# A change to a kernel

A Trainium2 kernel in raw Bass for eight cores. Each change is traced through the code before it is run; then its result is given, and at the end why.

## The inputs

From the reference program:

~~~python
kernel_name = 'mk_adaln_d1_jaxref_1024_bcaef6'
def setup_inputs(seed: int = 0):
    np.random.seed(seed)
    _w = jnp.asarray
    def _L0_attn_setup():
        import jax, jax.numpy as jnp
        import numpy as np
        B, S, H = (8, 1024, 1024)
        HEADS = 8
        HD = H // HEADS
        LAMBDA_INIT = 0.8
        LN_EPS = 1e-05
        key = jax.random.key(seed)
        ks = jax.random.split(key, 16)
        xavier = float(np.sqrt(6.0 / (H + H)))
        inp = {'hidden_states': jax.random.normal(ks[0], (B, S, H), dtype=jnp.float32), 'Wq': jax.random.uniform(ks[1], (H, H), jnp.float32, -xavier, xavier), 'bq': jnp.zeros((H,), jnp.float32), 'Wk': jax.random.uniform(ks[2], (H, H), jnp.float32, -xavier, xavier), 'bk': jnp.zeros((H,), jnp.float32), 'Wv': jax.random.uniform(ks[3], (H, H), jnp.float32, -xavier, xavier), 'bv': jnp.zeros((H,), jnp.float32), 'Wo': jax.random.uniform(ks[4], (H, H), jnp.float32, -xavier, xavier), 'bo': jnp.zeros((H,), jnp.float32), 'lambda_q1': 0.02 * jax.random.normal(ks[5], (HD,), jnp.float32), 'lambda_k1': 0.02 * jax.random.normal(ks[6], (HD,), jnp.float32), 'lambda_q2': 0.02 * jax.random.normal(ks[7], (HD,), jnp.float32), 'lambda_k2': 0.02 * jax.random.normal(ks[8], (HD,), jnp.float32), 'ln_w': jnp.ones((H,), jnp.float32), 'ln_b': jnp.zeros((H,), jnp.float32)}
        return inp
    _L0_attn_in = _L0_attn_setup()
    def _L0_ffn_setup():
        import jax, jax.numpy as jnp
        import numpy as np
        N_EMBD = 1024
        N_STATE = 4096
        key = jax.random.key(seed)
        k_x, k_w1, k_b1, k_w2, k_b2 = jax.random.split(key, 5)
        x = jax.random.normal(k_x, (4, 2048, N_EMBD), dtype=jnp.float32)
        w1 = jax.random.normal(k_w1, (N_EMBD, N_STATE), dtype=jnp.float32) * (1.0 / np.sqrt(N_EMBD))
        b1 = jax.random.normal(k_b1, (N_STATE,), dtype=jnp.float32) * 0.02
        w2 = jax.random.normal(k_w2, (N_STATE, N_EMBD), dtype=jnp.float32) * (1.0 / np.sqrt(N_STATE))
        b2 = jax.random.normal(k_b2, (N_EMBD,), dtype=jnp.float32) * 0.02
        return {'x': x, 'w1': w1, 'b1': b1, 'w2': w2, 'b2': b2}
    _L0_ffn_in = _L0_ffn_setup()
    _L0_c = _w((lambda *s: np.random.randn(*s).astype(np.float32) * 0.05)(8, 1024))
    _L0_wmod = _w((lambda *s: np.random.randn(*s).astype(np.float32) * 0.05)(1024, 6 * 1024) * (1024 ** -0.5))
    _d = {
        "L0_attn_hidden_states": _L0_attn_in["hidden_states"],
        "L0_attn_Wq": _L0_attn_in["Wq"],
        "L0_attn_bq": _L0_attn_in["bq"],
        "L0_attn_Wk": _L0_attn_in["Wk"],
        "L0_attn_bk": _L0_attn_in["bk"],
        "L0_attn_Wv": _L0_attn_in["Wv"],
        "L0_attn_bv": _L0_attn_in["bv"],
        "L0_attn_Wo": _L0_attn_in["Wo"],
        "L0_attn_bo": _L0_attn_in["bo"],
        "L0_attn_lambda_q1": _L0_attn_in["lambda_q1"],
        "L0_attn_lambda_k1": _L0_attn_in["lambda_k1"],
        "L0_attn_lambda_q2": _L0_attn_in["lambda_q2"],
        "L0_attn_lambda_k2": _L0_attn_in["lambda_k2"],
        "L0_attn_ln_w": _L0_attn_in["ln_w"],
        "L0_attn_ln_b": _L0_attn_in["ln_b"],
        "L0_ffn_w1": _L0_ffn_in["w1"],
        "L0_ffn_b1": _L0_ffn_in["b1"],
        "L0_ffn_w2": _L0_ffn_in["w2"],
        "L0_ffn_b2": _L0_ffn_in["b2"],
        "L0_c": _L0_c,
        "L0_wmod": _L0_wmod,
    }
    _x0 = _d["L0_attn_hidden_states"]
    _d["L0_attn_hidden_states"] = jax.random.normal(jax.random.fold_in(jax.random.key(seed), 1), (8, 4096, 1024), dtype=_x0.dtype)
    del _x0
    return _d
~~~

## The kernel

This version passes the check below. Parts that the changes do not touch are left out, as marked.

~~~python
import itertools
import numpy as np
from contextlib import ExitStack
import concourse.bass as bass
import concourse.mybir as mybir
from concourse.bass_utils import run_bass_kernel_spmd
F32 = mybir.dt.float32
BF16 = mybir.dt.bfloat16
AF = mybir.ActivationFunctionType
ALU = mybir.AluOpType
AXX = mybir.AxisListType.X
B, S, H, HEADS, HD, FF = 8, 4096, 1024, 8, 128, 4096
NT = S // 128
KT = H // 128
MT = FF // 128
CW = 512
NC = S // CW
QCW = 1024
NQC = S // QCW
NSEG = HEADS * NQC
NG = NSEG * NT
EPS = 1e-5
ISQ = float(1.0 / np.sqrt(HD))
LAMBDA_INIT = 0.8
OUT_SCALE = 1.0 - LAMBDA_INIT
NEG_HALF_LN_HD = float(-0.5 * np.log(HD))
R0 = 16512
RV = R0 + 65536
RW = RV + 33024
SL = [RW + 32768, RW + 49152, RW + 65536]
EX = SL[2] + 16384
AO = EX + 6144
SQ = AO + 4096
STG = SQ + 2048
CN = STG + 16384
C_C, C_BQ, C_BK, C_LNW, C_LNB, C_B1, C_L = 0, 8, 16, 24, 32, 40, 72
ORDER = [(h, qc) for h in range(6) for qc in range(NQC)]
ORDER += [(h, qc) for qc in range(NQC) for h in (6, 7)]
AVJ = [(0, 0), (0, 129), (0, 258), (1, 0), (1, 129), (1, 258), (2, 0), (2, 129)]
LAG = 3
class Waits:
    def __init__(self, engine):
        self.engine = engine
        self.passed = {}
    def wait_ge(self, sem, value):
        if self.passed.get(sem.name, 0) < value:
            self.engine.wait_ge(sem, value)
            self.passed[sem.name] = value
def use(atoms, after, before=()):
    return list(before), list(atoms), list(after)
def proj_use(h, c, w, after):
    return use([[("proj", h, c, w, kt)] for kt in range(KT)], [("proj_out", h, c, w)] + after)
def proj_uses(h, between):
    for c in range(NC):
        yield proj_use(h, c, 0, [] if c else [("square", h, c, 0)])
        if c:
            yield use([[("norm", h, c - 1)]], [("norm_out", h, c - 1), ("square", h, c, 0)])
        yield proj_use(h, c, 1, [("square", h, c, 1)])
        yield from between.get(c, ())
    yield use([[("norm", h, NC - 1)]], [("norm_out", h, NC - 1), ("bound_a", h)])
def bound_uses(h):
    yield use([[("bound_t", h)]], [("bound_t_out", h)])
    yield use([[("bound_b", h)]], [])
def mod2_use(j):
    load = [("mod2_load", j + 1)] if j < 7 else []
    atoms = [[("mod2", j, i, kt) for i in (i2, i2 + 1) for kt in range(KT)] for i2 in (0, 2)]
    return use(atoms, load + [("mod2_out", j)])
def head_uses(h):
    between = {1: [mod2_use(2 * h)], 5: [mod2_use(2 * h + 1)]} if h < 4 else {}
    if h >= 1:
        between[0] = bound_uses(h + 1)
    yield from proj_uses(h + 2, between)
def fold_uses():
    for ch in range(2):
        for i in range(2):
            yield use([[("wo_fold", ch, i, kt)] for kt in range(KT)],
                      [("wo_fold_out", ch, i, 0)] + [("later", ("wo_fold_out", ch, 1, n)) for n in range(1, KT)
                                             if i])
def tile_uses(t):
    def more(n, *steps):
        return list(steps) if t + n < NT else []
    def back(n, *steps):
        return list(steps) if t >= n else []
# ... lines 84 to 91 left out
FOLD_IT = 24 * NT + 14
TILE_IT = 26 * NT + 13
AT = {0: [("mod2_load", 0)], 24 * NT: [("wo_load",)],
# ... lines 95 to 103 left out
    def __init__(self, steps):
        self.steps, self.todo = steps, []
        self.atoms = self.after = None
        self.pause, self.credit, self.end = 0, 0.0, 0
    def give(self, uses, end):
        self.todo += uses
        self.end = end
    def left(self):
        return sum(len(a) for _, a, _ in self.todo) + len(self.atoms or ())
    def begin(self):
        before, self.atoms, self.after = self.todo.pop(0)
        self.atoms = list(self.atoms)
        self.steps.extend(before)
    def atom(self):
        self.steps.extend(self.atoms.pop(0))
        if not self.atoms:
            self.steps.extend(self.after)
            self.atoms = None
            self.pause = 2
# ... lines 123 to 141 left out
    def rest(self):
        while self.todo or self.atoms:
            if self.atoms is None:
                self.begin()
            self.atom()
        self.pause = 0
# ... lines 148 to 150 left out
    tiles = list(range(NT))
# ... lines 152 to 187 left out
        for _, atoms, after in tile_uses(t):
# ... lines 189 to 197 left out
USE_OF = {"proj": 4, "norm": 3, "bound_t": 2, "bound_b": 2, "mod2": 2, "wo_fold": 3, "wo": 3}
# ... lines 199 to 210 left out
        bank = next(cycle)
# ... lines 212 to 216 left out
def build_nc():
    nc = bass.Bass("TRN2", target_bir_lowering=False)
    def din(name, shape):
        return nc.dram_tensor(name, shape, F32, kind="ExternalInput").ap()
# ... lines 221 to 229 left out
    out_d = nc.dram_tensor("out", [S, H], F32, kind="ExternalOutput").ap()
    ao_scr = nc.dram_tensor("ao_scr", [S, H], BF16, kind="Internal").ap()
    x1_scr = nc.dram_tensor("x1_scr", [S, H], F32, kind="Internal").ap()
    g_scr = nc.dram_tensor("g_scr", [2, H], F32, kind="Internal").ap()
    h2_scr = nc.dram_tensor("h2_scr", [S, H], BF16, kind="Internal").ap()
    w2b = nc.dram_tensor("w2b", [FF, H], BF16, kind="Internal").ap()
    root = ExitStack()
    def at(name, n, dt, off, parts=128):
        return nc.alloc_sbuf_tensor_at(name, [parts, n], dt, offset=off)
# ... lines 239 to 259 left out
    sqA = [at("sqA%d" % i, CW, BF16, AO + 2048 + 1024 * i) for i in range(4)]
# ... lines 261 to 281 left out
    def const(name, n, dt):
        size = -(-n * (2 if dt == BF16 else 4) // 32) * 32
        t = at(name, n, dt, cn_off[0])
        cn_off[0] += size
        return t
    ident_b = const("ident_b", 128, BF16)
    p2m7 = const("p2m7", 128, F32)
# ... lines 289 to 297 left out
    nhl_c = const("nhl_c", 1, F32)
# ... lines 299 to 301 left out
    nk2 = [const("nk2_%d" % i, 2, BF16) for i in range(2)]
    bnd = [const("bnd%d" % i, 4, F32) for i in range(2)]
    bst = const("bst", 8 * 6, F32)
    mvA = [const("mvA%d" % i, 8, F32) for i in range(2)]
    rsA = [const("rsA%d" % i, 4, F32) for i in range(2)]
    nmA = [const("nmA%d" % i, 4, F32) for i in range(2)]
# ... lines 308 to 313 left out
    sc = [root.enter_context(nc.psum_tensor("sc%d" % i, [128, 1024], F32)) for i in range(2)]
    bk = [root.enter_context(nc.psum_tensor("bk%d" % i, [128, 512], F32)) for i in range(4)]
    def bank(i):
        if i < 4:
            return sc[i // 2][:, (i % 2) * 512:(i % 2 + 1) * 512]
        return bk[i - 4][:, :]
    def bank_bf(i):
        return bank(i).bitcast(BF16)
    def sem(name):
        return root.enter_context(nc.semaphore(name))
# ... lines 324 to 327 left out
    d_wv = [sem("d_wv%d" % i) for i in range(4)]
# ... lines 329 to 339 left out
    d_hf = [sem("d_hf%d" % i) for i in range(2)]
    d_xf = [sem("d_xf%d" % i) for i in range(4)]
    d_so = [sem("d_so%d" % i) for i in range(4)]
    s_const = sem("const")
    s_ident = sem("ident")
    p_start, v_start, a_start = sem("p_start"), sem("v_start"), sem("a_start")
    v_bn, v_mv, a_ln, a_rs, g_nm = (sem(n) for n in ("v_bn", "v_mv", "a_ln", "a_rs", "g_nm"))
    v_h, a_h = sem("v_h"), sem("a_h")
    p_T, v_hT, a_hT = sem("p_T"), sem("v_hT"), sem("a_hT")
    p_qk1, a_qk1, g_sq1, p_nm1 = (sem(n) for n in ("p_qk1", "a_qk1", "g_sq1", "p_nm1"))
    v_nk, p_bt = sem("v_nk"), sem("p_bt")
    v_wvc, p_v, v_v, g_ones = sem("v_wvc"), sem("p_v"), sem("v_v"), sem("g_ones")
    v_b0, v_b1, a_b2, p_b3, a_b4, v_b5 = (sem("bnd%d" % i) for i in range(6))
    p_sc, a_exp, p_av01, p_av, v_rec, v_av = (
        sem(n) for n in ("p_sc", "a_exp", "p_av01", "p_av", "v_rec", "v_av"))
    p_use, v_use, a_use = sem("p_use"), sem("v_use"), sem("a_use")
    v_sq, v_tg, v_gate, v_lnr, v_gab, v_ga = (
        sem(n) for n in ("v_sq", "v_tg", "v_gate", "v_lnr", "v_gab", "v_ga"))
# ... lines 358 to 362 left out
        sem(n) for n in ("v_hm", "g_gbb", "g_xb", "p_u", "a_u", "p_y", "v_y", "v_f"))
# ... lines 364 to 366 left out
    def done_pe(key):
        return uses[key][0] + 1
    def emptied(key):
        return use_sem[uses[key][2]], uses[key][3]
    last_proj = ("proj", 7, NC - 1, 1)
    def wait_x1(e, t):
        e.wait_ge(*emptied(("wo", t, 1)))
    def wait_hT(e, c, kt):
        if kt < 2:
            e.wait_ge(v_hT, c + 1)
        else:
            e.wait_ge(a_hT, 3 * c + kt // 2)
    def wait_h(e, t):
        c, i = t // 4, t % 4
        if i < 2:
            e.wait_ge(v_h, 2 * c + i + 1)
        else:
            e.wait_ge(a_h, 2 * c + i - 1)
    def wait_kq(e, h, what, c):
        if h < 2:
            e.wait_ge(a_qk1, 4 * c + 2 * h + what + 1)
        else:
            s, n = emptied(("proj", h, c, what))
            e.wait_ge(s, n)
    def wait_use(e, key):
        e.wait_ge(p_use, done_pe(key))
    def wait_bank(e, key):
        before = uses[key][4]
        b = uses[key][1]
        if before is not None:
            s, n = emptied(before)
            e.wait_ge(s, n)
        elif b == 7:
            e.wait_ge(a_b4, 2)
        else:
            e.wait_ge(a_exp, NG)
    wvv = wv_st[:, :].rearrange("p (k n) -> p k n", k=KT)
    Wvd = Wv_d[:, :].rearrange("(k p) n -> p k n", p=128)
    wm1v = wm1[:, :].rearrange("p (k n) -> p k n", k=KT)
    Wkqd = [d[:, :].rearrange("(k p) n -> p k n", p=128) for d in (Wk_d, Wq_d)]
    def seg_of(g):
        return ORDER[g // NT]
    def av_out(m, b):
        n = 3 if b < 2 else 2
        return n, bk[b][:, 0:129 * n].rearrange("p (j c) -> p j c", c=129)
    def tensor_program(tensor):
        pe = Waits(tensor)
        def mm(out, lhsT, rhs, start, stop):
            return tensor.matmul(out, lhsT, rhs, start=start, stop=stop, skip_group_check=True)
        pe.wait_ge(d_vec, 160)
        pe.wait_ge(s_ident, 1)
        mm(bank(7)[:, 0:76], rows[:, :], ident_f[0:76, 0:76], True, True).then_inc(p_start, 1)
        pe.wait_ge(v_start, 2)
        pe.wait_ge(s_const, 2)
        mm(bank(7)[:, 80:82], p2m7[:, :], lam4[:, 0:2], True, True).then_inc(p_start, 1)
        def transposes(c):
            pe.wait_ge(v_h, 2 * c + 2)
            pe.wait_ge(a_h, 2 * c + 2)
            for kp in range(4):
                b = kp
                if c and kp == 0:
                    pe.wait_ge(v_hT, c)
                elif c:
                    pe.wait_ge(a_hT, 3 * (c - 1) + kp)
                if b in (2, 3) and c > LAG + 1:
                    pe.wait_ge(v_v, 4 * (c - LAG - 1))
                for k2 in range(2):
                    kt = 2 * kp + k2
                    for i in range(4):
                        ins = tensor.transpose(
                            bank_bf(b)[:, k2 * 512 + i * 128:k2 * 512 + (i + 1) * 128],
                            h_bf[i][:, kt * 128:(kt + 1) * 128], ident_b[:, :])
                ins.then_inc(p_T, 1)
        def norms(c):
            for h in range(2):
                for w in range(2):
                    n = 4 * c + 2 * h + w
                    pe.wait_ge(g_sq1, n + 1)
                    if c == 0:
                        pe.wait_ge(v_start, 6)
                    for i in range(4):
                        col = NT * w + 4 * c + i
                        ins = mm(bank(6 + h)[:, col:col + 1], sqA[2 * h + w][:, i * 128:(i + 1) * 128],
                                 ones64[:, 0:1], True, True)
                    ins.then_inc(p_nm1, 1)
        def bound_t(h, b):
            return mm(bank(b)[0:2, 128:256], nk2[h % 2][:, 0:2], ident_b[:, :], True, True)
        def bound_b(h, b):
            return mm(bank(b)[:, 256:257], p2m7[0:2, :], bnd[h % 2][0:2, 2:3], True, True)
        def qk_first(c, h):
            for w in range(2):
                n = 4 * c + 2 * h + w
                b = 4 + w
                if n >= 2:
                    pe.wait_ge(a_qk1, n - 1)
                pe.wait_ge(d_wa, 32)
                for kt in range(KT):
                    wait_hT(pe, c, kt)
                    i = mm(bank(b), W01[w][:, kt * 256 + h * 128:kt * 256 + (h + 1) * 128],
                           hT[:, kt * S + c * CW:kt * S + (c + 1) * CW], kt == 0, kt == KT - 1)
                i.then_inc(p_qk1, 1)
        def v_proj(c):
            pe.wait_ge(v_wvc, KT)
            for i in range(4):
                t = 4 * c + i
                b = 2 + i % 2
                ct = min(c + LAG + 1, NC - 1)
                pe.wait_ge(a_hT, 3 * ct + b)
                if t >= 2:
                    pe.wait_ge(v_v, t - 1)
                for kt in range(KT):
                    ins = mm(bank(b), hT[:, kt * S + t * 128:kt * S + (t + 1) * 128],
                             Wvc[:, kt * CW:(kt + 1) * CW], kt == 0, kt == KT - 1)
                ins.then_inc(p_v, 1)
        pe.wait_ge(a_start, 1)
        transposes(0)
        for j in range(16):
            pe.wait_ge(d_wm[j // 4], 16)
            for kt in range(KT):
                i = mm(bank(6)[:, j:j + 1], wm1[:, kt * 2048 + j * 128:kt * 2048 + (j + 1) * 128],
                       silu_T[:, kt:kt + 1], kt == 0, kt == KT - 1)
        i.then_inc(p_start, 1)
        for c in range(NC):
            qk_first(c, 0)
            if c >= 1:
                norms(c - 1)
            if c + 1 < NC:
                transposes(c + 1)
            qk_first(c, 1)
            if c >= LAG:
                v_proj(c - LAG)
        norms(NC - 1)
        v_proj(NC - LAG)
        for h in range(2):
            pe.wait_ge(v_nk, h + 1)
            bound_t(h, 6 + h).then_inc(p_bt, 1)
        v_proj(NC - LAG + 1)
        for h in range(2):
            pe.wait_ge(a_b2, h + 1)
            bound_b(h, 6 + h).then_inc(p_b3, 1)
        for c in range(NC - LAG + 2, NC):
            v_proj(c)
        def av_bank(g, b):
            h, qc = seg_of(g)
            kt = g % NT
            for j in range(3 * b, min(3 * b + 3, 8)):
                off = AVJ[j][1]
                i = mm(bk[b][:, off:off + 129], expT[g % 4][:, j * 128:(j + 1) * 128],
                       v_aug[:, kt * 516 + (h % 4) * 129:kt * 516 + (h % 4 + 1) * 129],
                       kt == 0 and off == 0, kt == NT - 1)
            if b == 2:
                i.then_inc(p_av, 1)
            elif kt == NT - 1:
                i.then_inc(p_av01, 1)
# ... lines 521 to 550 left out
        for step in steps:
# ... lines 552 to 590 left out
            elif kind == "proj":
# ... lines 592 to 597 left out
                if kt == KT - 1:
                    i.then_inc(p_use, 1)
            elif kind == "norm":
                _, h, c = step
                wait_bank(pe, step)
                for w in range(2):
                    pe.wait_ge(v_sq, 2 * NC * (h - 2) + 2 * c + w + 1)
                    for i in range(4):
                        ins = mm(bank(7)[:, 4 * w + i:4 * w + i + 1],
                                 sqF[w][:, i * 128:(i + 1) * 128], ones64[:, 0:1], True, True)
                ins.then_inc(p_use, 1)
            elif kind == "bound_t":
                h = step[1]
                wait_bank(pe, step)
                pe.wait_ge(v_nk, h + 1)
                bound_t(h, 7).then_inc(p_use, 1)
            elif kind == "bound_b":
                h = step[1]
                wait_bank(pe, step)
                pe.wait_ge(a_b2, h + 1)
                bound_b(h, 7).then_inc(p_use, 1)
            elif kind == "mod2":
                _, j, i, kt = step
                if kt == 0 and i == 0:
                    wait_bank(pe, step[:2])
                    pe.wait_ge(d_wms, 16 * (j + 1))
                ins = mm(bank(7)[:, i:i + 1], wms[:, kt * 512 + i * 128:kt * 512 + (i + 1) * 128],
                         silu_T[:, kt:kt + 1], kt == 0, kt == KT - 1)
                if (i, kt) == (3, KT - 1):
                    ins.then_inc(p_use, 1)
            elif kind == "wo_fold":
                _, ch, i, kt = step
# ... lines 630 to 636 left out
                if kt == KT - 1:
                    ins.then_inc(p_use, 1)
            elif kind == "wo":
                _, t, ch, kt = step
# ... lines 641 to 659 left out
    def scalar_program(scalar):
        sa = Waits(scalar)
        def act(out, in_, fn, bias=0.0, scale=1.0):
            return scalar.activation(out, in_, fn, bias=bias, scale=scale)
        scalar.dma_start(bvbc[:, :], bv_d[:].partition_broadcast(128)).then_inc(d_bv, 16)
        sa.wait_ge(v_start, 1)
        act(silu_T[:, :], vecT[:, C_C:C_C + 8], AF.Silu).then_inc(a_start, 1)
        sa.wait_ge(p_start, 2)
        act(lam4[:, 2:4], bank(7)[:, 80:82], AF.Exp, scale=128.0).then_inc(a_start, 1)
        def rstd(c):
            mvv = mvA[c % 2][:, :].rearrange("p (i s) -> p i s", s=2)
            sa.wait_ge(v_mv, 4 * c + 4)
            sa.wait_ge(s_const, 2)
            act(rsA[c % 2][:, :], mvv[:, :, 1], AF.Ln, bias=eps_c[:, 0:1]).then_inc(a_ln, 1)
            sa.wait_ge(a_ln, c + 1)
            act(rsA[c % 2][:, :], rsA[c % 2][:, :], AF.Exp, scale=-0.5).then_inc(a_rs, 1)
        def norm(c):
            sa.wait_ge(g_nm, 2 * c + 2)
            if c:
                sa.wait_ge(p_T, 4 * c)
            for i in (2, 3):
                act(h_bf[i][:, :], xr[(4 * c + i) % 8][:, :], AF.Identity,
                    bias=nmA[c % 2][:, i:i + 1], scale=rsA[c % 2][:, i:i + 1]).then_inc(a_h, 1)
        def hT_out(c):
            for kp in range(1, 4):
                b = kp
                sa.wait_ge(p_T, 4 * c + kp + 1)
                sa.wait_ge(v_start, 6)
                for k2 in range(2):
                    kt = 2 * kp + k2
                    i = act(hT[:, kt * S + c * CW:kt * S + (c + 1) * CW],
                            bank_bf(b)[:, k2 * 512:(k2 + 1) * 512], AF.Identity,
                            bias=saT[:, kt:kt + 1], scale=caT[:, kt:kt + 1])
                i.then_inc(a_hT, 1)
        def qk_out(c, h):
            for w, (dst, col) in enumerate(((kS[h], C_BK), (qS[h], C_BQ))):
                sa.wait_ge(p_qk1, 4 * c + 2 * h + w + 1)
                act(dst[:, c * CW:(c + 1) * CW], bank(4 + w), AF.Identity,
                    bias=vecT[:, col + h:col + h + 1]).then_inc(a_qk1, 1)
        rstd(0)
        norm(0)
        hT_out(0)
        rstd(1)
        norm(1)
        for c in range(NC):
            qk_out(c, 0)
            if c + 1 < NC:
                hT_out(c + 1)
            qk_out(c, 1)
            if c + 2 < NC:
                rstd(c + 2)
                norm(c + 2)
        def bound_ln(h):
            sa.wait_ge(v_b1, h + 1)
            act(bnd[h % 2][0:2, 2:3], bnd[h % 2][0:2, 1:2], AF.Ln).then_inc(a_b2, 1)
        def bound_exp(h, b):
            return act(bnd[h % 2][:, 3:4], bank(b)[:, 256:257], AF.Exp, bias=nhl_c[:, 0:1], scale=64.0)
        for h in range(2):
            bound_ln(h)
        for h in range(2):
            sa.wait_ge(p_b3, h + 1)
            bound_exp(h, 6 + h).then_inc(a_b4, 1)
        def gelu(b, mt):
            n = MT * b + mt
            sa.wait_ge(p_u, n + 1)
            act(g_sb[mt][:, :], bank(n % 3), AF.Gelu,
                bias=vecT[:, C_B1 + mt:C_B1 + mt + 1]).then_inc(a_u, 1)
        for step in steps:
            kind = step[0]
            if kind == "qk":
                g = step[1]
                h, qc = seg_of(g)
                sa.wait_ge(p_sc, g + 1)
                sa.wait_ge(v_b5, h + 1)
                if g >= 4:
                    sa.wait_ge(p_av, g - 3)
                act(expT[g % 4][:, :], sc[g % 2][:, :], AF.Exp, bias=Bneg[:, h:h + 1],
                    scale=ISQ).then_inc(a_exp, 1)
            elif kind == "bound_t_out":
                bound_ln(step[1])
            elif kind == "bound_b":
                wait_use(sa, step)
                bound_exp(step[1], 7).then_inc(a_use, 1)
            elif kind == "up":
                gelu(step[1], step[2])
        for b in range(1, NC):
            for mt in range(MT):
                gelu(b, mt)
    def vector_program(vector):
        ve = Waits(vector)
        def tt(out, a, b, op):
            return vector.tensor_tensor(out, a, b, op)
        def ts(out, a, s1, s2, op0, op1=None):
            if op1 is None:
                return vector.tensor_scalar(out, a, s1, None, op0)
            return vector.tensor_scalar(out, a, s1, s2, op0, op1)
        def stt(out, a, s, b, op0, op1):
            return vector.scalar_tensor_tensor(out, a, s, b, op0, op1)
        ve.wait_ge(s_const, 1)
        ts(ident_f[:, :], iota_t[:, :], 0.0, None, ALU.is_equal)
        ts(ident_b[:, :], iota_t[:, :], 0.0, None, ALU.is_equal).then_inc(s_ident, 1)
        ve.wait_ge(p_start, 1)
        vector.tensor_copy(vecT[:, :], bank(7)[:, 0:76]).then_inc(v_start, 1)
        lv = vecT[:, C_L:C_L + 4].rearrange("p (a b) -> p a b", b=2)
        ve.wait_ge(v_start, 1)
        tt(lam4[:, 0:2], lv[:, :, 0], lv[:, :, 1], ALU.mult).then_inc(v_start, 1)
        ve.wait_ge(a_start, 2)
        tt(lam4[:, 4:5], lam4[:, 2:3], lam4[:, 3:4], ALU.subtract).then_inc(v_start, 1)
        ve.wait_ge(v_start, 3)
        ts(lamneg[:, :], lam4[:, 4:5], LAMBDA_INIT, -1.0, ALU.add, ALU.mult).then_inc(v_start, 1)
        ve.wait_ge(v_start, 4)
        ve.wait_ge(d_bv, 16)
        stt(bveff[:, :], bvbc[:, CW:H], lamneg[:, 0:1], bvbc[:, 0:CW], ALU.mult,
            ALU.add).then_inc(v_start, 1)
        def stats(c, tiles):
            for i in tiles:
                t = 4 * c + i
                x = xr[t % 8]
                ve.wait_ge(d_x[t % 8], 16 * (t // 8 + 1))
                vector.bn_stats(bst[:, 12 * i:12 * i + 6], x[:, 0:512])
                vector.bn_stats(bst[:, 12 * i + 6:12 * i + 12], x[:, 512:1024]).then_inc(v_bn, 1)
                ve.wait_ge(v_bn, t + 1)
                vector.bn_aggr(mvA[c % 2][:, 2 * i:2 * i + 2],
                               bst[:, 12 * i:12 * i + 12]).then_inc(v_mv, 1)
        def norm(c):
            ve.wait_ge(a_rs, c + 1)
            if c:
                ve.wait_ge(p_T, 4 * c)
            for i in range(2):
                ts(h_bf[i][:, :], xr[(4 * c + i) % 8][:, :], mvA[c % 2][:, 2 * i:2 * i + 1],
                   rsA[c % 2][:, i:i + 1], ALU.subtract, ALU.mult).then_inc(v_h, 1)
        def hT_out(c):
            ve.wait_ge(p_T, 4 * c + 1)
            ve.wait_ge(v_start, 6)
            for kt in range(2):
                i = ts(hT[:, kt * S + c * CW:kt * S + (c + 1) * CW],
                       bank_bf(0)[:, kt * 512:(kt + 1) * 512], caT[:, kt:kt + 1],
                       saT[:, kt:kt + 1], ALU.mult, ALU.add)
            i.then_inc(v_hT, 1)
        def wv_combine(q):
            ve.wait_ge(d_wv[q], 16)
            ve.wait_ge(v_start, 4)
            for kt in (2 * q, 2 * q + 1):
                stt(Wvc[:, kt * CW:(kt + 1) * CW], wvv[:, kt, CW:H], lamneg[:, 0:1],
                    wvv[:, kt, 0:CW], ALU.mult, ALU.add).then_inc(v_wvc, 1)
        def v_out(c, tiles=range(4)):
            ve.wait_ge(v_start, 5)
            for i in tiles:
                t = 4 * c + i
                ve.wait_ge(p_v, t + 1)
                tt(v_aug[:, t * 516:(t + 1) * 516].rearrange("p (j c) -> p j c", j=4)[:, :, 0:128],
                   bank(2 + i % 2).rearrange("p (j c) -> p j c", j=4),
                   bveff[:, :].rearrange("p (j c) -> p j c", j=4), ALU.add).then_inc(v_v, 1)
        def part_max(h, norms):
            vector.reduce_max(nk2[h % 2][:, 0:2], norms.rearrange("p (w n) -> p w n", w=2),
                              axis=AXX).then_inc(v_nk, 1)
        def bound_max(h, b):
            return vector.reduce_max(bnd[h % 2][0:2, 0:1], bank(b)[0:2, 128:256], axis=AXX)
        def bound_clamp(h):
            r = h % 2
            ts(bnd[r][0:2, 1:2], bnd[r][0:2, 0:1], 1e-30, None, ALU.max).then_inc(v_b1, 1)
        stats(0, range(4))
        norm(0)
        ve.wait_ge(p_start, 3)
        vector.tensor_copy(saT[:, :], bank(6)[:, 0:8])
        ts(caT[:, :], bank(6)[:, 8:16], 1.0, None, ALU.add).then_inc(v_start, 1)
        hT_out(0)
        stats(1, range(4))
        norm(1)
        for c in range(NC):
            if c + 2 < NC:
                stats(c + 2, range(2))
            if c + 1 < NC:
                hT_out(c + 1)
            if c + 2 < NC:
                stats(c + 2, range(2, 4))
            if c == LAG:
                wv_combine(2)
                wv_combine(3)
            if c >= LAG:
                v_out(c - LAG, range(2))
            if c + 2 < NC:
                norm(c + 2)
            if c >= LAG:
                v_out(c - LAG, range(2, 4))
            if c == LAG - 1:
                wv_combine(0)
                wv_combine(1)
        ve.wait_ge(p_nm1, 4 * NC)
        for h in range(2):
            part_max(h, bank(6 + h)[:, 0:2 * NT])
        v_out(NC - LAG)
        for h in range(2):
            ve.wait_ge(p_bt, h + 1)
            bound_max(h, 6 + h).then_inc(v_b0, 1)
            ve.wait_ge(v_b0, h + 1)
            bound_clamp(h)
        v_out(NC - LAG + 1)
        for h in range(2):
            ve.wait_ge(a_b4, h + 1)
            ts(Bneg[:, h:h + 1], bnd[h][:, 3:4], -1.0, None, ALU.mult).then_inc(v_b5, 1)
        for c in range(NC - LAG + 2, NC):
            v_out(c)
        def row_stats(o, src, mv, s_bn, s_mv, n):
            vector.bn_stats(bst[:, o:o + 6], src[:, 0:512])
            vector.bn_stats(bst[:, o + 6:o + 12], src[:, 512:1024]).then_inc(s_bn, 1)
            ve.wait_ge(s_bn, n)
            vector.bn_aggr(mv[:, :], bst[:, o:o + 12]).then_inc(s_mv, 1)
        def modulate(b):
            ve.wait_ge(d_hf[b % 2], 16 * (b // 2 + 1))
            for kt in range(KT):
                v = h2F[b % 2][:, kt * CW:(kt + 1) * CW]
                i = ts(v, v, cbT[:, kt:kt + 1], sbT[:, kt:kt + 1], ALU.mult, ALU.add)
            i.then_inc(v_hm, 1)
        n_gab = 0
        for step in steps:
# ... lines 876 to 901 left out
            elif kind == "square":
# ... lines 903 to 906 left out
                if (h, c) != (2, 0):
                    wait_use(ve, ("norm", h, c - 1) if c else ("norm", h - 1, NC - 1))
                tt(sqF[w][:, :], dst[:, cs], dst[:, cs], ALU.mult).then_inc(v_sq, 1)
            elif kind == "norm_out":
                _, h, c = step
                wait_use(ve, ("norm", h, c))
                vector.tensor_copy(
                    nall[h % 2][:, :].rearrange("p (w n) -> p w n", w=2)[:, :, 4 * c:4 * c + 4],
                    bank(7)[:, 0:8].rearrange("p (w i) -> p w i", w=2)).then_inc(v_use, 1)
            elif kind == "bound_a":
                h = step[1]
                ve.wait_ge(*emptied(("norm", h, NC - 1)))
                part_max(h, nall[h % 2][:, :])
            elif kind == "bound_t_out":
                h = step[1]
                wait_use(ve, ("bound_t", h))
                bound_max(h, 7).then_inc(v_use, 1)
                ve.wait_ge(*emptied(("bound_t", h)))
                bound_clamp(h)
            elif kind == "bound_b":
                h = step[1]
                ve.wait_ge(*emptied(step))
                ts(Bneg[:, h:h + 1], bnd[h % 2][:, 3:4], -1.0, None, ALU.mult).then_inc(v_b5, 1)
            elif kind == "mod2_out":
                j = step[1]
                wait_use(ve, ("mod2", j))
                if j < 2:
                    vector.tensor_copy(sbT[:, 4 * j:4 * j + 4], bank(7)[:, 0:4]).then_inc(v_use, 1)
                elif j < 4:
                    ts(cbT[:, 4 * j - 8:4 * j - 4], bank(7)[:, 0:4], 1.0, None,
                       ALU.add).then_inc(v_use, 1)
                else:
                    if j > 4:
                        ve.wait_ge(d_g[(j - 1) % 2], 16 * ((j - 1) // 2 - 1))
                    ts(tg[0][:, :], bank(7)[:, 0:4], 0.0, 2.0, ALU.is_ge, ALU.mult)
                    vector.tensor_copy(tg[1][:, :], bank(7)[:, 0:4]).then_inc(v_use, 1)
                    ve.wait_ge(*emptied(("mod2", j)))
                    stt(tg[1][:, :], tg[1][:, :], -1.0, tg[1][:, :], ALU.mult,
# ... lines 945 to 1011 left out
        for t in range(NT):
            if t % 4 == 0 and 4 <= t < NT - 4:
                modulate(t // 4 + 1)
            for ch in range(2):
                n = 2 * t + ch
                cs = slice(ch * 512, (ch + 1) * 512)
                ve.wait_ge(p_y, n + 1)
                tt(yt[ch][:, :], bank(3 + n % 4), gb_b[:, cs], ALU.mult).then_inc(v_y, 1)
                ve.wait_ge(v_y, n + 1)
                ve.wait_ge(g_xb, t + 1)
                tt(x1f[t % 4][:, cs], x1f[t % 4][:, cs], yt[ch][:, :], ALU.add).then_inc(v_f, 1)
    def gpsimd_program(gpsimd):
        po = Waits(gpsimd)
        gpsimd.iota(iota_t[:, :], pattern=[[-1, 128]], base=0, channel_multiplier=1,
                    allow_small_or_imprecise_dtypes=True).then_inc(s_const, 1)
        gpsimd.memset(p2m7[:, :], 2.0 ** -7)
        gpsimd.memset(ones64[:, :], 1.0)
        gpsimd.memset(eps_c[:, :], EPS)
        gpsimd.memset(nh_c[:, :], -0.5)
        gpsimd.memset(nhl_c[:, :], NEG_HALF_LN_HD).then_inc(s_const, 1)
        for j in range(4):
            if j == 3:
                for i in range(2):
                    gpsimd.dma_start(W01[i][:, :].rearrange("p (k n) -> p k n", k=KT),
                                     Wkqd[i][:, :, 0:256]).then_inc(d_wa, 16)
            gpsimd.dma_start(wm1v[:, :, j * 512:(j + 1) * 512],
                             wmod_d[:, j * 512:(j + 1) * 512].rearrange("(k p) n -> p k n", p=128)
                             ).then_inc(d_wm[j], 16)
        def rstd(c):
            mvv = mvA[c % 2][:, :].rearrange("p (i s) -> p i s", s=2)
            po.wait_ge(a_rs, c + 1)
            gpsimd.tensor_tensor(nmA[c % 2][:, :], mvv[:, :, 0], rsA[c % 2][:, :],
                                 ALU.mult).then_inc(g_nm, 1)
            po.wait_ge(g_nm, 2 * c + 1)
            gpsimd.tensor_scalar(nmA[c % 2][:, :], nmA[c % 2][:, :], -1.0, None,
                                 ALU.mult).then_inc(g_nm, 1)
        def squares(c, h):
            for w, dst in enumerate((kS[h], qS[h])):
                n = 4 * c + 2 * h + w
                src = dst[:, c * CW:(c + 1) * CW]
                po.wait_ge(a_qk1, n + 1)
                if c:
                    po.wait_ge(p_nm1, n - 3)
                gpsimd.tensor_tensor(sqA[2 * h + w][:, :], src, src, ALU.mult).then_inc(g_sq1, 1)
        rstd(0)
        rstd(1)
        for c in range(NC):
            squares(c, 0)
            squares(c, 1)
            if c + 2 < NC:
                rstd(c + 2)
        po.wait_ge(v_wvc, KT)
        gpsimd.memset(v_aug[:, :].rearrange("p (t c) -> p t c", c=129)[:, :, 128:129],
                      1.0).then_inc(g_ones, 1)
        po.wait_ge(v_h, 2 * NC)
        po.wait_ge(a_h, 2 * NC)
        for i in range(2):
            gpsimd.dma_start(Wre[i][:, :].rearrange("p (k n) -> p k n", k=KT),
                             Wkqd[i][:, :, 256:H]).then_inc(d_wb, 16)
        n_rt = 0
        for step in steps:
            kind = step[0]
            if kind == "mod2_load":
                j = step[1]
                col = (3 * H, 4 * H, 2 * H, 5 * H)[j // 2] + (j % 2) * 512
                if j:
                    wait_use(po, ("mod2", j - 1))
                else:
                    po.wait_ge(p_T, 4 * NC)
                gpsimd.dma_start(wms[:, :].rearrange("p (k n) -> p k n", k=KT),
                                 wmod_d[:, col:col + 512].rearrange("(k p) n -> p k n", p=128)
# ... lines 1083 to 1136 left out
        for t in range(NT):
            po.wait_ge(d_xf[t % 4], 16 * (t // 4 + 1))
            gpsimd.tensor_tensor(x1f[t % 4][:, :], x1f[t % 4][:, :], gbb2[:, :],
                                 ALU.add).then_inc(g_xb, 1)
    def sync_program(sync):
        sp = Waits(sync)
        for off, n, d in ((C_C, 8, c_d), (C_BQ, 8, bq_d), (C_BK, 8, bk_d), (C_LNW, 8, lnw_d),
                          (C_LNB, 8, lnb_d), (C_B1, 32, b1_d)):
            sync.dma_start(rows[off:off + n, :], d[:].rearrange("(k p) -> k p", p=128)).then_inc(d_vec, 16)
        for i, d in enumerate((lq1_d, lk1_d, lq2_d, lk2_d)):
            sync.dma_start(rows[C_L + i:C_L + i + 1, :], d[None, :]).then_inc(d_vec, 16)
        def x_first(c):
            for i in range(4):
                t = 4 * c + i
                if t >= 8:
                    wait_h(sp, t - 8)
                if c:
                    sp.wait_ge(d_wm[3], 16)
                sync.dma_start(xr[t % 8][:, :], x_d[t * 128:(t + 1) * 128, :]).then_inc(d_x[t % 8], 16)
        x_first(0)
        x_first(1)
        for c in range(2, NC):
            x_first(c)
            if c in (4, 5):
                for q in (2 * c - 8, 2 * c - 7):
                    sync.dma_start(wvv[:, 2 * q:2 * q + 2, :],
                                   Wvd[:, 2 * q:2 * q + 2, :]).then_inc(d_wv[q], 16)
        def h2_load(b):
            for t in range(4 * b, 4 * b + 4):
                sp.wait_ge(d_h2[t % 3], 16 * (t // 3 + 1))
            if b >= 2:
                sp.wait_ge(p_u, MT * (b - 1))
            elif b == 1:
                sp.wait_ge(p_av, NG)
                for m in (NSEG - 2, NSEG - 1):
                    sp.wait_ge(d_ao[m % 2], 16 * (m // 2 + 1))
            else:
                sp.wait_ge(p_sc, 24 * NT)
            sync.dma_start_transpose(h2F[b % 2][:, :].rearrange("p (k n) -> p k n", k=KT),
                                     h2_scr[b * CW:(b + 1) * CW, :]).then_inc(d_hf[b % 2], 16)
        for step in steps:
# ... lines 1178 to 1255 left out
        def x1_load(t):
            if t >= 4:
                sp.wait_ge(d_so[t % 4], 16 * (t // 4))
            sync.dma_start(x1f[t % 4][:, :], x1_scr[t * 128:(t + 1) * 128, :]).then_inc(d_xf[t % 4], 16)
# ... lines 1260 to 1282 left out
_NC_CACHE = None
def kernel(**inputs):
    global _NC_CACHE
    if _NC_CACHE is None:
        _NC_CACHE = build_nc()
# ... lines 1288 to 1325 left out
~~~

## The check

Each version is built for the chip and then run in the instruction-level simulator with its race detector on. The run must end, and the outputs must be finite and agree with the reference within bounds. A version can fail by a data race, a semaphore race, a deadlock, NaN or inf, wrong values, a read of memory that it has not written, or a refusal by the build. The simulator fills memory that was never written with NaN and refuses most reads of bytes that still belong to an earlier tile. The race detector takes semaphore waits and drains, with what follows from them, as order. Queue order serves between TensorE's matmuls and transposes, except in the row-tile case below; on another engine it does not order a compute instruction's write after an earlier compute instruction's read, whatever the distance. It also counts as data races, when nothing orders them, two engines on one PSUM bank and 32-partition quadrant, reads included; two matmuls from different row tiles of one tiling mode into one bank and quadrant; and two Pool instructions in which different Q7 cores both read or both write the same 16 partitions, the cores being counted from each operand's start partition. A wait on an engine's compute instruction covers its earlier compute instructions. Most reads of SBUF or PSUM bytes last written under another tensor's name are refused, padding included.

## Change 1, to the kernel above

~~~diff
--- before.py
+++ after.py
@@ -37,7 +37,8 @@
 ORDER = [(h, qc) for h in range(6) for qc in range(NQC)]
 ORDER += [(h, qc) for qc in range(NQC) for h in (6, 7)]
 AVJ = [(0, 0), (0, 129), (0, 258), (1, 0), (1, 129), (1, 258), (2, 0), (2, 129)]
-LAG = 3
+TB = (0, 1, 2, 0)
+VB = (3, 6)
 class Waits:
     def __init__(self, engine):
         self.engine = engine
@@ -343,7 +344,7 @@
     s_const = sem("const")
     s_ident = sem("ident")
     p_start, v_start, a_start = sem("p_start"), sem("v_start"), sem("a_start")
-    v_bn, v_mv, a_ln, a_rs, g_nm = (sem(n) for n in ("v_bn", "v_mv", "a_ln", "a_rs", "g_nm"))
+    v_bn, v_mv, a_ln, a_rs, v_nm = (sem(n) for n in ("v_bn", "v_mv", "a_ln", "a_rs", "v_nm"))
     v_h, a_h = sem("v_h"), sem("a_h")
     p_T, v_hT, a_hT = sem("p_T"), sem("v_hT"), sem("a_hT")
     p_qk1, a_qk1, g_sq1, p_nm1 = (sem(n) for n in ("p_qk1", "a_qk1", "g_sq1", "p_nm1"))
@@ -423,13 +424,12 @@
             pe.wait_ge(v_h, 2 * c + 2)
             pe.wait_ge(a_h, 2 * c + 2)
             for kp in range(4):
-                b = kp
+                b = TB[kp] if c else kp
                 if c and kp == 0:
+                    pe.wait_ge(a_hT, 3 * c)
                     pe.wait_ge(v_hT, c)
-                elif c:
-                    pe.wait_ge(a_hT, 3 * (c - 1) + kp)
-                if b in (2, 3) and c > LAG + 1:
-                    pe.wait_ge(v_v, 4 * (c - LAG - 1))
+                elif c and kp == 3:
+                    pe.wait_ge(v_hT, c + 1)
                 for k2 in range(2):
                     kt = 2 * kp + k2
                     for i in range(4):
@@ -445,14 +445,14 @@
                     if c == 0:
                         pe.wait_ge(v_start, 6)
                     for i in range(4):
-                        col = NT * w + 4 * c + i
-                        ins = mm(bank(6 + h)[:, col:col + 1], sqA[2 * h + w][:, i * 128:(i + 1) * 128],
+                        col = 2 * NT * h + NT * w + 4 * c + i
+                        ins = mm(bank(7)[:, col:col + 1], sqA[2 * h + w][:, i * 128:(i + 1) * 128],
                                  ones64[:, 0:1], True, True)
                     ins.then_inc(p_nm1, 1)
-        def bound_t(h, b):
-            return mm(bank(b)[0:2, 128:256], nk2[h % 2][:, 0:2], ident_b[:, :], True, True)
-        def bound_b(h, b):
-            return mm(bank(b)[:, 256:257], p2m7[0:2, :], bnd[h % 2][0:2, 2:3], True, True)
+        def bound_t(h, off=128):
+            return mm(bank(7)[0:2, off:off + 128], nk2[h % 2][:, 0:2], ident_b[:, :], True, True)
+        def bound_b(h, off=128):
+            return mm(bank(7)[:, off + 128:off + 129], p2m7[0:2, :], bnd[h % 2][0:2, 2:3], True, True)
         def qk_first(c, h):
             for w in range(2):
                 n = 4 * c + 2 * h + w
@@ -465,15 +465,15 @@
                     i = mm(bank(b), W01[w][:, kt * 256 + h * 128:kt * 256 + (h + 1) * 128],
                            hT[:, kt * S + c * CW:kt * S + (c + 1) * CW], kt == 0, kt == KT - 1)
                 i.then_inc(p_qk1, 1)
-        def v_proj(c):
+        def v_proj(c, tiles=range(4)):
             pe.wait_ge(v_wvc, KT)
-            for i in range(4):
+            for i in tiles:
                 t = 4 * c + i
-                b = 2 + i % 2
-                ct = min(c + LAG + 1, NC - 1)
-                pe.wait_ge(a_hT, 3 * ct + b)
+                b = VB[i % 2]
                 if t >= 2:
                     pe.wait_ge(v_v, t - 1)
+                else:
+                    pe.wait_ge(v_start, 6)
                 for kt in range(KT):
                     ins = mm(bank(b), hT[:, kt * S + t * 128:kt * S + (t + 1) * 128],
                              Wvc[:, kt * CW:(kt + 1) * CW], kt == 0, kt == KT - 1)
@@ -488,24 +488,33 @@
         i.then_inc(p_start, 1)
         for c in range(NC):
             qk_first(c, 0)
-            if c >= 1:
-                norms(c - 1)
-            if c + 1 < NC:
+            qk_first(c, 1)
+            if c == 0:
+                transposes(1)
+                continue
+            norms(c - 1)
+            if c == 1:
+                v_proj(0)
+            if c < NC - 2:
+                v_proj(c, (0, 1))
                 transposes(c + 1)
-            qk_first(c, 1)
-            if c >= LAG:
-                v_proj(c - LAG)
+                v_proj(c, (2, 3))
+            elif c == NC - 2:
+                v_proj(c, (0,))
+                transposes(c + 1)
+                v_proj(c, (1,))
+        v_proj(NC - 2, (2, 3))
+        v_proj(NC - 1, (0,))
         norms(NC - 1)
-        v_proj(NC - LAG)
+        v_proj(NC - 1, (1,))
+        pe.wait_ge(v_nk, 2)
         for h in range(2):
-            pe.wait_ge(v_nk, h + 1)
-            bound_t(h, 6 + h).then_inc(p_bt, 1)
-        v_proj(NC - LAG + 1)
+            bound_t(h, 128 + 129 * h).then_inc(p_bt, 1)
+        v_proj(NC - 1, (2,))
+        pe.wait_ge(a_b2, 2)
         for h in range(2):
-            pe.wait_ge(a_b2, h + 1)
-            bound_b(h, 6 + h).then_inc(p_b3, 1)
-        for c in range(NC - LAG + 2, NC):
-            v_proj(c)
+            bound_b(h, 128 + 129 * h).then_inc(p_b3, 1)
+        v_proj(NC - 1, (3,))
         def av_bank(g, b):
             h, qc = seg_of(g)
             kt = g % NT
@@ -610,12 +619,12 @@
                 h = step[1]
                 wait_bank(pe, step)
                 pe.wait_ge(v_nk, h + 1)
-                bound_t(h, 7).then_inc(p_use, 1)
+                bound_t(h).then_inc(p_use, 1)
             elif kind == "bound_b":
                 h = step[1]
                 wait_bank(pe, step)
                 pe.wait_ge(a_b2, h + 1)
-                bound_b(h, 7).then_inc(p_use, 1)
+                bound_b(h).then_inc(p_use, 1)
             elif kind == "mod2":
                 _, j, i, kt = step
                 if kt == 0 and i == 0:
@@ -674,7 +683,7 @@
             sa.wait_ge(a_ln, c + 1)
             act(rsA[c % 2][:, :], rsA[c % 2][:, :], AF.Exp, scale=-0.5).then_inc(a_rs, 1)
         def norm(c):
-            sa.wait_ge(g_nm, 2 * c + 2)
+            sa.wait_ge(v_nm, c + 1)
             if c:
                 sa.wait_ge(p_T, 4 * c)
             for i in (2, 3):
@@ -682,7 +691,7 @@
                     bias=nmA[c % 2][:, i:i + 1], scale=rsA[c % 2][:, i:i + 1]).then_inc(a_h, 1)
         def hT_out(c):
             for kp in range(1, 4):
-                b = kp
+                b = TB[kp] if c else kp
                 sa.wait_ge(p_T, 4 * c + kp + 1)
                 sa.wait_ge(v_start, 6)
                 for k2 in range(2):
@@ -696,29 +705,23 @@
                 sa.wait_ge(p_qk1, 4 * c + 2 * h + w + 1)
                 act(dst[:, c * CW:(c + 1) * CW], bank(4 + w), AF.Identity,
                     bias=vecT[:, col + h:col + h + 1]).then_inc(a_qk1, 1)
-        rstd(0)
-        norm(0)
-        hT_out(0)
-        rstd(1)
-        norm(1)
         for c in range(NC):
+            rstd(c)
+            norm(c)
+            hT_out(c)
             qk_out(c, 0)
-            if c + 1 < NC:
-                hT_out(c + 1)
             qk_out(c, 1)
-            if c + 2 < NC:
-                rstd(c + 2)
-                norm(c + 2)
         def bound_ln(h):
             sa.wait_ge(v_b1, h + 1)
             act(bnd[h % 2][0:2, 2:3], bnd[h % 2][0:2, 1:2], AF.Ln).then_inc(a_b2, 1)
-        def bound_exp(h, b):
-            return act(bnd[h % 2][:, 3:4], bank(b)[:, 256:257], AF.Exp, bias=nhl_c[:, 0:1], scale=64.0)
+        def bound_exp(h, off=128):
+            return act(bnd[h % 2][:, 3:4], bank(7)[:, off + 128:off + 129], AF.Exp, bias=nhl_c[:, 0:1],
+                       scale=64.0)
         for h in range(2):
             bound_ln(h)
+        sa.wait_ge(p_b3, 2)
         for h in range(2):
-            sa.wait_ge(p_b3, h + 1)
-            bound_exp(h, 6 + h).then_inc(a_b4, 1)
+            bound_exp(h, 128 + 129 * h).then_inc(a_b4, 1)
         def gelu(b, mt):
             n = MT * b + mt
             sa.wait_ge(p_u, n + 1)
@@ -739,7 +742,7 @@
                 bound_ln(step[1])
             elif kind == "bound_b":
                 wait_use(sa, step)
-                bound_exp(step[1], 7).then_inc(a_use, 1)
+                bound_exp(step[1]).then_inc(a_use, 1)
             elif kind == "up":
                 gelu(step[1], step[2])
         for b in range(1, NC):
@@ -781,8 +784,13 @@
                 ve.wait_ge(v_bn, t + 1)
                 vector.bn_aggr(mvA[c % 2][:, 2 * i:2 * i + 2],
                                bst[:, 12 * i:12 * i + 12]).then_inc(v_mv, 1)
+        def shift(c):
+            mvv = mvA[c % 2][:, :].rearrange("p (i s) -> p i s", s=2)
+            ve.wait_ge(a_rs, c + 1)
+            stt(nmA[c % 2][:, :], mvv[:, :, 0], -1.0, rsA[c % 2][:, :], ALU.mult,
+                ALU.mult).then_inc(v_nm, 1)
         def norm(c):
-            ve.wait_ge(a_rs, c + 1)
+            shift(c)
             if c:
                 ve.wait_ge(p_T, 4 * c)
             for i in range(2):
@@ -808,13 +816,13 @@
                 t = 4 * c + i
                 ve.wait_ge(p_v, t + 1)
                 tt(v_aug[:, t * 516:(t + 1) * 516].rearrange("p (j c) -> p j c", j=4)[:, :, 0:128],
-                   bank(2 + i % 2).rearrange("p (j c) -> p j c", j=4),
+                   bank(VB[i % 2]).rearrange("p (j c) -> p j c", j=4),
                    bveff[:, :].rearrange("p (j c) -> p j c", j=4), ALU.add).then_inc(v_v, 1)
         def part_max(h, norms):
             vector.reduce_max(nk2[h % 2][:, 0:2], norms.rearrange("p (w n) -> p w n", w=2),
                               axis=AXX).then_inc(v_nk, 1)
-        def bound_max(h, b):
-            return vector.reduce_max(bnd[h % 2][0:2, 0:1], bank(b)[0:2, 128:256], axis=AXX)
+        def bound_max(h, off=128):
+            return vector.reduce_max(bnd[h % 2][0:2, 0:1], bank(7)[0:2, off:off + 128], axis=AXX)
         def bound_clamp(h):
             r = h % 2
             ts(bnd[r][0:2, 1:2], bnd[r][0:2, 0:1], 1e-30, None, ALU.max).then_inc(v_b1, 1)
@@ -826,40 +834,42 @@
         hT_out(0)
         stats(1, range(4))
         norm(1)
-        for c in range(NC):
-            if c + 2 < NC:
-                stats(c + 2, range(2))
-            if c + 1 < NC:
-                hT_out(c + 1)
-            if c + 2 < NC:
-                stats(c + 2, range(2, 4))
-            if c == LAG:
-                wv_combine(2)
-                wv_combine(3)
-            if c >= LAG:
-                v_out(c - LAG, range(2))
-            if c + 2 < NC:
-                norm(c + 2)
-            if c >= LAG:
-                v_out(c - LAG, range(2, 4))
-            if c == LAG - 1:
-                wv_combine(0)
-                wv_combine(1)
+        hT_out(1)
+        for q in range(4):
+            wv_combine(q)
+        for i in range(4):
+            v_out(0, (i,))
+            stats(2, (i,))
+        norm(2)
+        v_out(1, (0, 1))
+        hT_out(2)
+        v_out(1, (2, 3))
+        for c in range(2, NC - 2):
+            stats(c + 1, range(4))
+            norm(c + 1)
+            v_out(c, (0, 1))
+            hT_out(c + 1)
+            v_out(c, (2, 3))
+        stats(NC - 1, range(4))
+        norm(NC - 1)
+        v_out(NC - 2, (0,))
+        hT_out(NC - 1)
+        v_out(NC - 2, (1, 2, 3))
+        v_out(NC - 1, (0,))
         ve.wait_ge(p_nm1, 4 * NC)
         for h in range(2):
-            part_max(h, bank(6 + h)[:, 0:2 * NT])
-        v_out(NC - LAG)
+            part_max(h, bank(7)[:, 2 * NT * h:2 * NT * (h + 1)])
+        v_out(NC - 1, (1,))
+        ve.wait_ge(p_bt, 2)
         for h in range(2):
-            ve.wait_ge(p_bt, h + 1)
-            bound_max(h, 6 + h).then_inc(v_b0, 1)
+            bound_max(h, 128 + 129 * h).then_inc(v_b0, 1)
             ve.wait_ge(v_b0, h + 1)
             bound_clamp(h)
-        v_out(NC - LAG + 1)
+        v_out(NC - 1, (2,))
         for h in range(2):
             ve.wait_ge(a_b4, h + 1)
             ts(Bneg[:, h:h + 1], bnd[h][:, 3:4], -1.0, None, ALU.mult).then_inc(v_b5, 1)
-        for c in range(NC - LAG + 2, NC):
-            v_out(c)
+        v_out(NC - 1, (3,))
         def row_stats(o, src, mv, s_bn, s_mv, n):
             vector.bn_stats(bst[:, o:o + 6], src[:, 0:512])
             vector.bn_stats(bst[:, o + 6:o + 12], src[:, 512:1024]).then_inc(s_bn, 1)
@@ -920,7 +930,7 @@
             elif kind == "bound_t_out":
                 h = step[1]
                 wait_use(ve, ("bound_t", h))
-                bound_max(h, 7).then_inc(v_use, 1)
+                bound_max(h).then_inc(v_use, 1)
                 ve.wait_ge(*emptied(("bound_t", h)))
                 bound_clamp(h)
             elif kind == "bound_b":
@@ -1037,14 +1047,6 @@
             gpsimd.dma_start(wm1v[:, :, j * 512:(j + 1) * 512],
                              wmod_d[:, j * 512:(j + 1) * 512].rearrange("(k p) n -> p k n", p=128)
                              ).then_inc(d_wm[j], 16)
-        def rstd(c):
-            mvv = mvA[c % 2][:, :].rearrange("p (i s) -> p i s", s=2)
-            po.wait_ge(a_rs, c + 1)
-            gpsimd.tensor_tensor(nmA[c % 2][:, :], mvv[:, :, 0], rsA[c % 2][:, :],
-                                 ALU.mult).then_inc(g_nm, 1)
-            po.wait_ge(g_nm, 2 * c + 1)
-            gpsimd.tensor_scalar(nmA[c % 2][:, :], nmA[c % 2][:, :], -1.0, None,
-                                 ALU.mult).then_inc(g_nm, 1)
         def squares(c, h):
             for w, dst in enumerate((kS[h], qS[h])):
                 n = 4 * c + 2 * h + w
@@ -1053,13 +1055,9 @@
                 if c:
                     po.wait_ge(p_nm1, n - 3)
                 gpsimd.tensor_tensor(sqA[2 * h + w][:, :], src, src, ALU.mult).then_inc(g_sq1, 1)
-        rstd(0)
-        rstd(1)
         for c in range(NC):
             squares(c, 0)
             squares(c, 1)
-            if c + 2 < NC:
-                rstd(c + 2)
         po.wait_ge(v_wvc, KT)
         gpsimd.memset(v_aug[:, :].rearrange("p (t c) -> p t c", c=129)[:, :, 128:129],
                       1.0).then_inc(g_ones, 1)
@@ -1155,12 +1153,10 @@
                 sync.dma_start(xr[t % 8][:, :], x_d[t * 128:(t + 1) * 128, :]).then_inc(d_x[t % 8], 16)
         x_first(0)
         x_first(1)
+        for q in range(4):
+            sync.dma_start(wvv[:, 2 * q:2 * q + 2, :], Wvd[:, 2 * q:2 * q + 2, :]).then_inc(d_wv[q], 16)
         for c in range(2, NC):
             x_first(c)
-            if c in (4, 5):
-                for q in (2 * c - 8, 2 * c - 7):
-                    sync.dma_start(wvv[:, 2 * q:2 * q + 2, :],
-                                   Wvd[:, 2 * q:2 * q + 2, :]).then_inc(d_wv[q], 16)
         def h2_load(b):
             for t in range(4 * b, 4 * b + 4):
                 sp.wait_ge(d_h2[t % 3], 16 * (t // 3 + 1))
~~~

### Trace

1. The hunks, in order.
- Constants: `LAG` goes; `TB = (0, 1, 2, 0)` and `VB = (3, 6)` name PSUM banks.
- Semaphore `g_nm` becomes `v_nm`.
- `transposes`: banks from `TB` for c ≥ 1, new waits on `a_hT`, `v_hT`.
- `norms`, `bound_t`, `bound_b`: all in bank 7, columns 0..127, then offset `off`.
- `v_proj`: tile subsets, banks 3 and 6, the `ct` wait replaced.
- TensorE main loop: V projection of chunk c in iteration c for chunks 1 to 5, chunk 0 in iteration 1; new tail.
- Step calls `bound_t(h)`, `bound_b(h)`.
- ScalarE: `norm` waits on `v_nm`, `hT_out` uses `TB`, plain loop order, bound tail.
- VectorE: `shift` writes `nmA`; `v_out` banks; new order; bound tail.
- Pool: `rstd` removed.
- SP: `wvv` loads follow `x_first(1)`.

2. Transposes, banks 0, 1, 2, 0. For c=1, kp=0 rewrites bank 0, last read by VectorE `hT_out(0)`; `a_hT` ≥ 3 and `v_hT` ≥ 1 stand before it. Those also empty banks 1, 2 and 3 of chunk 0. At kp=3 bank 0 is written again, and `pe.wait_ge(v_hT, c + 1)` asks for 2, VectorE's increment after both reads of chunk 1. ScalarE reads bank 0 only after `p_T` ≥ 8, hence after VectorE. For c=2, kp=0 overwrites what ScalarE's kp=3 read: `a_hT` ≥ 6 covers it. For c=7 the values are 21, 7 and 8. ScalarE and VectorE never share bank 0 unordered.

3. V projection. Tile 0 writes bank 3, last used by kp=3 of chunk 0. Could ScalarE still be reading it? TensorE passed `a_hT` ≥ 3 in `transposes(1)`, issued before `v_proj(0)`. Tile 1 writes bank 6, where the first modulation product was; `saT` and `caT` read it and `v_start` reaches 6 on the second read, which the `else` branch waits for. Tile 17 uses bank 6 after tile 15: `v_v` ≥ 16 is tile 15's drain. Tile 31 waits for 30, i.e. tile 29. The operand `hT` of chunk c was already waited for by `qk_first(c, 0)`: `v_hT` ≥ c+1, `a_hT` up to 3c+3.

4. Bank 7 in the prologue. Columns: `2 * NT * h + NT * w + 4 * c + i` runs 0 to 64+32+28+3 = 127. The bound pieces take 128..255 and 256, then 257..384 and 385, inside 512. Earlier readers (`vecT`, the lambda exponentials) precede `v_start` 6, which `norms(0)` waits for. Each norm, transpose and bound is a single start-and-stop product, so the bank-wide clearing of written-bits that the Trainium skill's PSUM page describes spoils no sum.
Is there a bank conflict between h=0 and h=1? VectorE's `part_max` for both follows `p_nm1` ≥ 32; TensorE's pair of `bound_t` follows `v_nk` ≥ 2; VectorE's `bound_max` follows `p_bt` ≥ 2; `bound_b` follows `a_b2` ≥ 2, which needs both clamps; `bound_exp` follows `p_b3` ≥ 2. Each side waits for the whole pair. Later uses of bank 7 wait `a_b4` ≥ 2.

5. `shift`. Operands: `mvv[:, :, 0]`, [128,4] with step 2, and `rsA`, both fp32 in SBUF; -1.0 is the immediate. That is legal on VectorE. The read of `mvA` after `bn_aggr` on the same engine is ordered: `a_rs` ≥ c+1 needs ScalarE's wait `v_mv` ≥ 4c+4. The overwrite of `nmA[c % 2]` must follow ScalarE's `norm(c-2)`; `a_rs` c+1 is a later ScalarE instruction, so it covers that.

6. Same-engine overwrites. `stats(c)` writes `mvA[c % 2]`, last read by VectorE in `shift(c-2)` and `norm(c-2)`. `norm(c-1)` comes before and waited `p_T` ≥ 4(c-1); `transposes(c-2)` had waited `v_h` ≥ 2(c-2)+2. Ordered. `bst` is overwritten after `a_rs` ≥ c, which implies `v_mv` ≥ 4c. ScalarE's `rsA[c % 2]` in `rstd(c)` follows its reads in `norm(c-2)`: `norm(c-1)` waited on `p_T`, which waited on `a_h`. VectorE's reads of it precede `v_mv` ≥ 4c+4.

7. Deadlock, first trips. ScalarE now does `rstd(1)` after `qk_out(0, 1)`; VectorE's `norm(1)` waits for `a_rs` 2. TensorE reaches `qk_first(0, 1)` with only `a_qk1` and `hT` chunk 0 needed, so that clears. `transposes(1)` needs `v_h` 4, `a_h` 4, then `v_hT` 2 at kp=3; VectorE's `hT_out(1)` needs only `p_T` 5. Next VectorE runs `wv_combine`, then alternates `v_out(0, i)` and `stats(2, i)`; TensorE's tiles 4 and 5 need `v_v` 3 and 4. `norm(2)` needs `a_rs` 3, behind `qk_out(1, 1)`, already issued by TensorE.

8. Deadlock, middle and end. c=2: TensorE does tiles 8, 9, then `transposes(3)` with `v_h` 8; VectorE does `norm(3)`, `v_out(2, (0, 1))`, `hT_out(3)`, matching. c=6: tile 24, `transposes(7)`, tile 25 against `norm(7)`, `v_out` 24, `hT_out(7)`, 25, 26, 27. Tail: tiles 26, 27, 28, `norms(7)`, 29, bounds, 30, bounds, 31. VectorE drains 28 before waiting `p_nm1` 32; tile 30 needs `v_v` 29, tile 31 needs 30, and VectorE drains 30 before waiting on `a_b4`. No cycle.

9. Pool and semaphores. The removed `rstd` takes both `g_nm` increments with it; the only printed waits on it were ScalarE's and its own, both gone. `squares` still waits `p_nm1` ≥ n-3, which `norms(c-1)` supplies in iteration c.

10. Early Wv load. `wvv` is now written after `d_wm[3]` ≥ 16 alone, where formerly SP had seen chunk 2 normalised. Does `wv_st` share bytes with `wm1`, which TensorE may still be reading? The allocations are among the omitted lines, so no overlap is shown. If `wv_st` lies under `v_aug`, as `po.wait_ge(v_wvc, KT)` before the memset allows, `v_out(0)` is still ordered: `p_v` ≥ 1 needs `v_wvc` ≥ 8.

11. Handover to attention. Bank 3 (in `sc[1]`) and bank 6 (`bk[2]`) are last read by `v_out` of tiles 30 and 31. TensorE itself passed only `v_v` 30. The first score and attention-value waits are in omitted lines. The former tail also left tiles 30 and 31 in banks 2 and 3, so `sc[1]` needed a `v_v` wait there; a TensorE wait for 32 before the first `bk[2]` write would cover bank 6 as well. This stays the main open risk.

12. Weighing. Every printed bank reuse, same-engine overwrite and wait cycle closes. The riskiest new access is VectorE's bank-6 read of tile 31 against the first attention write to `bk[2]`; within the prologue, the second write of bank 0 is closed by `pe.wait_ge(v_hT, c + 1)`. The remaining doubt is a data race through the unseen start of attention or the place of `wv_st`. The forecast is that the version passes.

Verdict before the run: it passes the check (chance of passing: 72 in 100).

### Result

The version passed the check.

## Why change 1 passed

A near version failed with a data race:

~~~text
PsumBankConflict: PSUM bank conflict (core 0): PE WRITE(bk3) and the earlier DVE READ(bk3) both use PSUM bank 7, partitions 0-31, and nothing orders them: the earlier instruction is DVE instruction #184 and engine PE is only synchronized with DVE instructions through #183.
Prior Instruction I-24894 : DVE TensorReduce out=[dt.bfloat16@nk2_1_174_set:[[2, 128], [1, 2]]] in=[dt.float32@bk3_set+64:[[512, 128], [32, 2], [1, 32]]] op=AluOpType.max axis=AxisListType.X  update:S[v_nk]++1
[cut]
~~~

From that version to this one:

~~~diff
--- before.py
+++ after.py
@@ -508,10 +508,10 @@
         norms(NC - 1)
         v_proj(NC - 1, (1,))
+        pe.wait_ge(v_nk, 2)
         for h in range(2):
-            pe.wait_ge(v_nk, h + 1)
             bound_t(h, 128 + 129 * h).then_inc(p_bt, 1)
         v_proj(NC - 1, (2,))
+        pe.wait_ge(a_b2, 2)
         for h in range(2):
-            pe.wait_ge(a_b2, h + 1)
             bound_b(h, 128 + 129 * h).then_inc(p_b3, 1)
         v_proj(NC - 1, (3,))
@@ -720,6 +720,6 @@
         for h in range(2):
             bound_ln(h)
+        sa.wait_ge(p_b3, 2)
         for h in range(2):
-            sa.wait_ge(p_b3, h + 1)
             bound_exp(h, 128 + 129 * h).then_inc(a_b4, 1)
         def gelu(b, mt):
@@ -861,6 +861,6 @@
             part_max(h, bank(7)[:, 2 * NT * h:2 * NT * (h + 1)])
         v_out(NC - 1, (1,))
+        ve.wait_ge(p_bt, 2)
         for h in range(2):
-            ve.wait_ge(p_bt, h + 1)
             bound_max(h, 128 + 129 * h).then_inc(v_b0, 1)
             ve.wait_ge(v_b0, h + 1)
~~~

The change moves both heads' first-phase norms and bounds into bank 7, so TensorE, VectorE and ScalarE take turns on one bank. It could break most easily where head 0's bound work starts while head 1's earlier stage still touches that bank.

The near version kept per-head waits. With `pe.wait_ge(v_nk, h + 1)`, head 0's `bound_t` waits only for `v_nk` ≥ 1, the first `part_max`. The second `part_max`, DVE instruction #184, reads `bk3_set+64` (head 1's norm columns) and raises `v_nk` itself; the message says TensorE was synchronized only through #183. Different columns do not help: the PSUM page says two engines on one bank and quadrant collide whatever the address, reads included.

The passing version puts `pe.wait_ge(v_nk, 2)` before both `bound_t` calls, so both reads are complete. `ve.wait_ge(p_bt, 2)`, `pe.wait_ge(a_b2, 2)` and `sa.wait_ge(p_b3, 2)` do the same for the next hand-overs: reads after both transposes, products after both maxima (through `v_b0`, `v_b1` and `a_b2`), exponentials after both products. The message names only the first pair; whether the other three per-head waits would fail alone is not run. Before the change head h used bank `6 + h`, so the per-head waits were enough.

On a chip. No chip run of this version is shown, and a pass in the simulator leaves that open.

The trace in hindsight. The forecast was right, and step 4 decided it: it follows the pairwise waits on `v_nk`, `p_bt`, `a_b2` and `p_b3` in bank 7. Step 12 names another place as riskiest, though the near version broke at step 4's.

One false step: step 7, "`norm(2)` needs `a_rs` 3, behind `qk_out(1, 1)`, already issued by TensorE". It is the products behind `p_qk1` that TensorE issues; `qk_out` is ScalarE's. The absence of a cycle stands.

Steps 10 and 11 rest on left-out lines: the place of `wv_st` and the first attention waits. The pass settles both for the checker.

To carry over. When work on two heads is moved from separate PSUM banks into one and, as here, both heads go through it stage by stage, recheck every per-head semaphore wait between engines: each stage that touches the bank must be ordered after both heads' previous stage in it, since disjoint columns of one bank and quadrant still conflict.
